# A change to a kernel

A Trainium2 kernel in raw Bass. Each change is traced through the code before it is run; then its result is given, and at the end why.

## The inputs

From the reference program:

~~~python
kernel_name = 'mk_adaln_d2_jaxref_r8_69e230'
~~~

The reference program's inputs, by name, type and shape:

~~~text
L0_attn_x: float32 [1, 2048, 128]
L0_attn_norm_w: float32 [128]
L0_attn_in_proj_w: float32 [512, 128]
L0_attn_conv_w: float32 [256, 1, 4]
L0_attn_conv_b: float32 [256]
L0_attn_x_proj_w: float32 [96, 256]
L0_attn_dt_proj_w: float32 [256, 64]
L0_attn_dt_proj_b: float32 [256]
L0_attn_A_log: float32 [256, 16]
L0_attn_D: float32 [256]
L0_attn_out_proj_w: float32 [128, 256]
L0_ffn_n1_w: float32 [128]
L0_ffn_n2_w: float32 [128]
L0_ffn_wq: float32 [128, 128]
L0_ffn_wk: float32 [128, 128]
L0_ffn_wv: float32 [128, 128]
L0_ffn_wo: float32 [128, 128]
L0_ffn_qn_w: float32 [8]
L0_ffn_kn_w: float32 [8]
L0_ffn_gate_w: float32 [4, 128]
L0_ffn_e0_up: float32 [256, 128]
L0_ffn_e0_down: float32 [128, 256]
L0_ffn_e1_w1: float32 [256, 128]
L0_ffn_e1_w2: float32 [256, 128]
L0_ffn_e1_down: float32 [128, 256]
L0_ffn_e2_l1: float32 [256, 128]
L0_ffn_e2_l2: float32 [256, 256]
L0_ffn_e2_l3: float32 [256, 256]
L0_ffn_e2_l4: float32 [128, 256]
L0_ffn_e3_down: float32 [128, 128]
L0_ffn_e3_up: float32 [256, 128]
L0_ffn_e3_out: float32 [128, 256]
L0_c: float32 [1, 128]
L0_wmod: float32 [128, 768]
L1_attn_encoder_query: float32 [8, 128, 16]
L1_attn_encoder_value: float32 [8, 128, 16]
L1_attn_mn_w1: float32 [128, 64]
L1_attn_mn_b1: float32 [64]
L1_attn_mn_w2: float32 [64, 128]
L1_attn_mn_b2: float32 [128]
L1_attn_base_metric: float32 [8, 16]
L1_attn_decoder: float32 [128, 128]
L1_attn_hebbian_U: float32 [8, 16, 4]
L1_attn_hebbian_V: float32 [8, 4, 16]
L1_ffn_w_gate: float32 [352, 128]
L1_ffn_w_up: float32 [352, 128]
L1_ffn_w_down: float32 [128, 352]
L1_c: float32 [1, 128]
L1_wmod: float32 [128, 768]
~~~

## The kernel

This version passes the check below. Parts that the changes do not touch are left out, as marked.

~~~python
from contextlib import ExitStack
import numpy as np
import concourse.bass as bass
from concourse import mybir
F32 = mybir.dt.float32
BF16 = mybir.dt.bfloat16
I32 = mybir.dt.int32
ALU = mybir.AluOpType
ACT = mybir.ActivationFunctionType
AX = mybir.AxisListType
P = 128
T = 2048
C = 128
NT = T // P
NCH = 4
CH = T // NCH
DI = 256
NST = 16
NCONV = 4
DTR = 64
XD = DTR + 2 * NST
TC = CH
HEADS = 16
HD = C // HEADS
GH = 4
NG = HEADS // GH
MZ = 32
# ... lines 28 to 39 left out
BQ = 32
# ... lines 41 to 51 left out
def weight_columns():
    packs = [
        [("c0", 1), ("c1", 1), ("wmod0", 768), ("wmod1", 768), ("ident", P), ("norm_w", 1)],
        [("in_proj", 2 * DI), ("conv_w", 8), ("conv_b", 2), ("x_proj", 2 * XD), ("dt_proj", DI),
# ... lines 56 to 80 left out
def adaln_layers_kernel(nc, x_dram, pack_dram, out_dram):
    cols, widths = weight_columns()
    ctx = ExitStack()
    with ctx:
# ... lines 85 to 87 left out
        def sem(name):
            if name not in sems:
                sems[name] = ctx.enter_context(nc.semaphore(name))
            return sems[name]
        ps = ctx.enter_context(nc.psum_tensor("ps", [P, 8 * 512], F32))
        def bank(n, width=512, at=0):
            return ps[:, n * 512 + at:n * 512 + at + width]
        packs = [sb(f"pack{n}", [P, w]) for n, w in enumerate(widths)]
        def w(name, lo=0, hi=None, rows=P):
            n, at, width = cols[name]
            return packs[n][0:rows, at + lo:at + (width if hi is None else hi)]
# ... lines 99 to 133 left out
        shift_dram = nc.dram_tensor("shift_dram", (3, HEADS, T), BF16).ap()
        ones_dram = nc.dram_tensor("ones_dram", (3, NH1, TP), BF16).ap()
        block = ctx.enter_context(nc.Block())
        A = Arena()
        xs = A.take([2, T + NCONV - 1])
# ... lines 139 to 141 left out
        du = A.take([2, T])
# ... lines 143 to 147 left out
        bc_parts = A.take([2, T], BF16)
# ... lines 149 to 156 left out
        def layernorm_stats(v, c):
# ... lines 158 to 165 left out
            v.tensor_scalar(var[:, 4 * c:4 * c + 4], mv[:, 4 * c:4 * c + 4, 1], 1e-5, None, ALU.add)\
                .then_inc(sem("var_ready"), 1)
        def layernorm_rows(v, chain, c, out, layer=None, shift=None):
# ... lines 169 to 175 left out
            if layer is not None and shift is not None:
# ... lines 177 to 179 left out
                i = v.tensor_tensor(o, o, mod[:, layer, shift, :].unsqueeze(1).to_broadcast([P, 4, C]), ALU.add)
# ... lines 181 to 190 left out
        def rms_rows_scalar(s, tag, c, tiles=range(4)):
# ... lines 192 to 194 left out
            for t in [4 * c + j for j in tiles]:
                s.activation(hn[:, t, :], h[:, t, :], ACT.Copy, scale=rms[:, t:t + 1]).then_inc(sem("rows_ready"), 1)
# ... lines 197 to 202 left out
        def rms_pool(g, tag, c, eps):
# ... lines 204 to 206 left out
            g.tensor_scalar(ms[:, rows], ms[:, rows], 1.0 / C, eps, ALU.mult, ALU.add).then_inc(sem("ms_ready"), 1)
# ... lines 208 to 215 left out
        def turn_scalar(s, tag, c, scale, bias=None, pad=0, at=None):
            s.wait_ge(sem("turned"), turn_count(tag, c))
            dst = hT[:, pad + c * CH:pad + (c + 1) * CH]
            b = bank(c if at is None else at)
            if bias is None:
                i = s.activation(dst, b, ACT.Copy, scale=scale)
            else:
                i = s.activation(dst, b, ACT.Identity, scale=scale, bias=bias)
            i.then_inc(sem("cols_ready"), 1)
        def turn_vector(v, tag, c, scale, at):
            v.wait_ge(sem("turned"), turn_count(tag, c))
            v.tensor_scalar(hT[:, c * CH:(c + 1) * CH], bank(at), scale, None, ALU.mult).then_inc(sem("cols_ready"), 1)
        def squares_vector(v, tag, c):
            n = NCH * ROOTS.index(tag) + c + 1
            v.wait_ge(sem("h_rows_ready"), n)
            for t in range(4 * c, 4 * c + 4):
                v.scalar_tensor_tensor(hn[:, t, :], h[:, t, :], 1.0, h[:, t, :], ALU.mult, ALU.mult,
                                       accum_out=ms[:, t:t + 1]).then_inc(sem("squares_ready"), 1)
        def rms_rows_vector(v, tag, c):
            n = NCH * ROOTS.index(tag) + c + 1
            v.wait_ge(sem("squares_ready"), 4 * n)
            v.wait_ge(sem("rms_ready"), n)
            for t in range(4 * c, 4 * c + 4):
                v.tensor_scalar(hn[:, t, :], h[:, t, :], rms[:, t:t + 1], None, ALU.mult).then_inc(sem("rows_ready"), 1)
        def turn_tensor(pe, tag, c, at=None):
            if tag == "o":
                pe.wait_ge(sem("attended"), NG * (c + 1))
            else:
                pe.wait_ge(sem("rows_ready"), NT * ROWS[tag] + 4 * (c + 1))
            for j in range(4):
                i = pe.transpose(bank(c if at is None else at, P, j * P), hn[:, 4 * c + j, :], ident)
            i.then_inc(sem("turned"), 1)
        ITS = NCH * NST
        B_BANK, C_BANK, DECAY_BANK, SUM_BANK, OUT_BANK = 0, 1, 3, 5, 7
        GATE_AT, X_AT, RSTD_AT, NORM_AT, SCALE_AT, SHIFT_AT = 0, 2, 4, 5, 7, 8
        SQUARES_AT, RMS_AT, ROWS_AT, TURN_AT, COLS_AT = 9, 11, 12, 13, 15
        ZEROS = 3 * HEADS * T // P // 2
        ONES = 3 * NH1 * TP // P // 2
        PAIR_OF_ONES = float(np.frombuffer(np.uint32(0x3F803F80).tobytes(), np.float32)[0])
        MOD_BANK = (0, 6)
        MOD_COLS = 400
        def modulation_vector(v, chain, l):
            v.wait_ge(sem("mod_rows_ready"), l + 1)
            if l == 1:
                v.wait_ge(sem("mod_cols_ready"), 1)
            for part in range(2):
                chain(v.tensor_copy(mod[:, l, 3 * part:3 * part + 3, :].rearrange("p a b -> p (a b)"),
                                    bank(MOD_BANK[l] + part, 384)))
            if l == 1:
                chain(v.tensor_copy(modT[:, 0:1], bank(MOD_BANK[1], 1, MOD_COLS)))
                chain(v.tensor_scalar(modT[:, 1:2], bank(MOD_BANK[1], 1, MOD_COLS + 1), 1.0, None, ALU.add))
            v.tensor_scalar(mod[:, l, 1, :], mod[:, l, 1, :], 1.0, None, ALU.add).then_inc(sem("mod_copied"), 1)
            v.wait_ge(sem("mod_copied"), l + 1)
            chain(v.tensor_scalar(mod[:, l, 4, :], mod[:, l, 4, :], 1.0, None, ALU.add))
        def gates_vector(v, chain, l):
            sign, size = silu_b[:, 0, :], silu_b[:, 1, :]
            for n in (2, 5):
                chain(v.tensor_scalar(sign, mod[:, l, n, :], 0.0, 2.0, ALU.is_ge, ALU.mult))
                chain(v.scalar_tensor_tensor(size, mod[:, l, n, :], -1.0, mod[:, l, n, :], ALU.mult, ALU.max))
                chain(v.tensor_scalar(size, size, 0.25, None, ALU.max))
                chain(v.tensor_scalar(sign, sign, -1.0, None, ALU.add))
                v.tensor_tensor(mod[:, l, n, :], sign, size, ALU.mult).then_inc(sem("gates_made"), 1)
                v.wait_ge(sem("gates_made"), 2 * l + (n + 1) // 3)
        def mamba_vector(v, chain):
            v.memset(mhalf[:, :], -0.5).then_inc(sem("mhalf_ready"), 1)
            v.memset(delta[:, 0, 0:ZEROS], 0.0).then_inc(sem("constants_made"), 1)
            v.memset(delta[:, 1, 0:ONES], PAIR_OF_ONES).then_inc(sem("constants_made"), 1)
            v.wait_ge(sem("silu_c_ready"), 1)
            for l in range(2):
                v.tensor_copy(silu_b[:, l, :], silu_c[:, l:l + 1].to_broadcast([P, P])).then_inc(sem("silu_b_ready"), 1)
            v.tensor_copy(identb[:, :], ident)
            v.wait_ge(sem("x_loaded"), 16)
            layernorm_stats(v, 0)
            modulation_vector(v, chain, 0)
            layernorm_stats(v, 1)
            for c in range(NCH):
                if c >= 1 and c + 1 < NCH:
                    layernorm_stats(v, c + 1)
                layernorm_rows(v, chain, c, h, 0, 0)
            modulation_vector(v, chain, 1)
            gates_vector(v, chain, 0)
            v.memset(xs[:, :, 0:NCONV - 1], 0.0).then_inc(sem("xs_pad"), 1)
            v.wait_ge(sem("xs_pad"), 1)
# ... lines 299 to 321 stand in the diff
                    .then_inc(sem("bc_parts_ready"), 1)
            def absolute(c):
                tok = slice(c * CH, (c + 1) * CH)
                v.wait_ge(sem("z_ready"), 2 * c + 2)
                v.scalar_tensor_tensor(du[:, :, tok], delta[:, :, tok], -1.0, delta[:, :, tok], ALU.mult,
                                       ALU.max).then_inc(sem("abs_ready"), 1)
            for c in range(NCH - 1):
                convolve(c)
            split_bc(0)
            convolve(NCH - 1)
            for c in range(1, NCH):
                split_bc(c)
                absolute(c - 1)
            absolute(NCH - 1)
            gates_vector(v, chain, 1)
            range_vector(v, chain)
            chain(v.tensor_reduce(silu_b[:, 1, 0:HEADS], ident.rearrange("p (h d) -> p h d", d=HD), AX.X, ALU.add))
            v.tensor_copy(head_ones.rearrange("p (h d) -> p h d", d=HD),
                          silu_b[:, 1, 0:HEADS].unsqueeze(2).to_broadcast([P, HEADS, HD])).then_inc(sem("head_ones_made"), 1)
            v.memset(eps_heads[:, :], 1.1920929e-07).then_inc(sem("head_ones_made"), 1)
            for c in range(NCH):
                tok = slice(c * CH, (c + 1) * CH)
                v.wait_ge(sem("log_ready"), c + 1)
                chain(v.scalar_tensor_tensor(delta[:, :, tok], delta[:, :, tok], 0.0, du[:, :, tok], ALU.max, ALU.add))
                v.tensor_tensor(du[:, :, tok], delta[:, :, tok], u[:, :, tok], ALU.mult).then_inc(sem("delta_ready"), 1)
            for it in range(ITS):
                c, n = it // NST, it % NST
                v.wait_ge(sem("inflow_ready"), it + 1)
                if it >= 2:
                    v.wait_ge(sem("read_ready"), it - 1)
                    v.wait_ge(sem("state_kept"), min(it - 1, ITS - NST))
                for hf in range(2):
                    v.wait_ge(sem("decay_ready"), 2 * it + hf + 1)
                    if c > 0 and hf == 0:
                        v.wait_ge(sem("state_kept"), NST * (c - 1) + n + 1)
                    first = 0.0 if c == 0 else state[:, n, hf:hf + 1]
                    v.tensor_tensor_scan(states[:, it % 2, hf, :], bank(DECAY_BANK + hf),
                                         inflow[:, it % 2, hf * TC:(hf + 1) * TC], first,
                                         ALU.mult, ALU.add).then_inc(sem("states_ready"), 1)
                v.wait_ge(sem("states_ready"), 2 * it + 2)
                v.wait_ge(sem("c_ready"), it + 1)
                if it >= 2:
                    v.wait_ge(sem("read_summed"), it - 1)
                v.tensor_tensor(read[:, it % 2, :].rearrange("p (a t) -> p a t", a=2), states[:, it % 2, :, :],
                                bank(C_BANK + it % 2).unsqueeze(1).to_broadcast([P, 2, TC]),
                                ALU.mult).then_inc(sem("read_ready"), 1)
                if c > 0:
                    finish_vector(v, chain, c - 1, n)
        def finish_vector(v, chain, c, n):
            tok = slice(c * CH, (c + 1) * CH)
            rows = slice(4 * c, 4 * c + 4)
            if n == GATE_AT:
                v.wait_ge(sem("read_summed"), NST * (c + 1))
                for hf in range(2):
                    v.tensor_tensor(gate_s[:, hf, tok], bank(SUM_BANK + hf), gate_s[:, hf, tok],
                                    ALU.mult).then_inc(sem("gated_ready"), 1)
            if n == X_AT:
                v.wait_ge(sem("mamba_out_ready"), c + 1)
                po = bank(OUT_BANK).rearrange("p (t c) -> p t c", c=C)
                v.wait_ge(sem("x_gated"), c + 1)
                chain(v.tensor_tensor(x[:, rows, :], po, x[:, rows, :], ALU.add))
                layernorm_stats(v, c)
            if n == NORM_AT:
                layernorm_rows(v, chain, c, h, 0, 3 if c == NCH - 1 else None)
        def mamba_scalar(s, chain):
            s.wait_ge(sem("pack0_loaded"), 16)
            s.activation(silu_c[:, :], w("c0", 0, 2), ACT.Silu).then_inc(sem("silu_c_ready"), 1)
            for k in range(3):
                idc = w("ident", 32 * k, 32 * k + 32)[32 * k:32 * k + 32, :]
                s.activation(bc_sel[32 * k:32 * k + 32, :, :], idc.unsqueeze(2).to_broadcast([32, 32, P]), ACT.Copy)\
                    .then_inc(sem("bc_sel_ready"), 1)
            s.wait_ge(sem("pack1_loaded"), 16)
            for hf in range(2):
                s.activation(d_diag[:, hf, :], ident, ACT.Copy, scale=w("D", hf, hf + 1)).then_inc(sem("bc_sel_ready"), 1)
            s.wait_ge(sem("constants_stored"), 32)
            for c in range(NCH + 1):
                if c < NCH:
                    squares_scalar(s, "a", c)
                if c > 0:
                    rms_rows_scalar(s, "a", c - 1)
                    turn_scalar(s, "a", c - 1, w("norm_w"), at=(c - 1) % 2)
                if c > 1:
                    inproj_scalar(s, c - 2)
            inner_scalar(s, 0)
            inproj_scalar(s, NCH - 1)
            for c in range(1, NCH + 2):
                if c < NCH:
                    inner_scalar(s, c)
                if c <= NCH:
                    low_scalar(s, c - 1)
                if c >= 2:
                    z_scalar(s, c - 2)
            s.activation(neg_a[:, :], w("A_log"), ACT.Exp).then_inc(sem("exp_a_ready"), 1)
            s.wait_ge(sem("exp_a_ready"), 1)
            chain(s.mul(neg_a[:, :], neg_a[:, :], -1.0))
            for c in range(NCH):
                tok = slice(c * CH, (c + 1) * CH)
                s.wait_ge(sem("abs_ready"), c + 1)
                s.activation(du[:, :, tok], du[:, :, tok], ACT.Exp, scale=-1.0).then_inc(sem("exp_ready"), 1)
            for c in range(NCH):
                tok = slice(c * CH, (c + 1) * CH)
                s.wait_ge(sem("exp_ready"), c + 1)
                s.activation(du[:, :, tok], du[:, :, tok], ACT.Ln, bias=1.0).then_inc(sem("log_ready"), 1)
            def copy_b(it):
                s.wait_ge(sem("b_ready"), it + 1)
                if it >= 2:
                    s.wait_ge(sem("inflow_ready"), it - 1)
                s.activation(b_wide[:, it % 2, :], bank(B_BANK), ACT.Copy).then_inc(sem("b_wide_ready"), 1)
            s.wait_ge(sem("pack2_loaded"), 16)
            s.wait_ge(sem("delta_ready"), 1)
            copy_b(0)
            copy_b(1)
            for it in range(ITS):
                c, n = it // NST, it % NST
                tok = slice(c * TC, (c + 1) * TC)
                if n == 0:
                    s.wait_ge(sem("delta_ready"), c + 1)
                for hf in range(2):
                    if it >= 1:
                        s.wait_ge(sem("states_ready"), 2 * (it - 1) + hf + 1)
                    s.activation(bank(DECAY_BANK + hf), delta[:, hf, tok], ACT.Exp,
                                 scale=neg_a[:, NST * hf + n:NST * hf + n + 1]).then_inc(sem("decay_ready"), 1)
                if 0 < it <= ITS - NST:
                    keep_state(s, it - 1)
                if it + 2 < ITS:
                    copy_b(it + 2)
                if c > 0:
                    finish_scalar(s, c - 1, n)
                if c == NCH - 1:
                    part_scalar(s, n)
                if c >= 2:
                    prepare_scalar(s, c - 2, n)
        def keep_state(s, it):
            s.wait_ge(sem("states_ready"), 2 * it + 2)
            s.activation(state[:, it % NST, :], states[:, it % 2, :, TC - 1], ACT.Copy)\
                .then_inc(sem("state_kept"), 1)
        def finish_scalar(s, c, n):
            for half in range(2):
                if n == SQUARES_AT + half:
                    squares_scalar(s, "b", c, range(2 * half, 2 * half + 2))
                if n == ROWS_AT + half:
                    rms_rows_scalar(s, "b", c, range(2 * half, 2 * half + 2))
            if n == COLS_AT:
                turn_scalar(s, "b", c, w("n1"), at=OUT_BANK)
# ... lines 466 to 472 stand in the diff
            return 2 + (4 * c + m) % 6
        def inproj_scalar(s, c):
            if c == 0:
                s.wait_ge(sem("xs_pad"), 1)
            for m in range(4):
# ... lines 478 to 483 stand in the diff
                        .then_inc(sem("gate_ready"), 1)
# ... lines 485 to 490 stand in the diff
            for hf in range(2):
                s.wait_ge(sem("dt_ready"), 2 * c + hf + 1)
                s.activation(delta[:, hf, tok], bank(2 + hf), ACT.Identity, bias=w("dt_b", hf, hf + 1))\
                    .then_inc(sem("z_ready"), 1)
        def mamba_tensor(pe):
            pe.wait_ge(sem("pack0_loaded"), 16)
            for l in range(2):
                pe.wait_ge(sem("silu_b_ready"), l + 1)
                for part in range(2):
                    i = pe.matmul(bank(MOD_BANK[l] + part, 384), silu_b[:, l, :],
                                  w(f"wmod{l}", 384 * part, 384 * part + 384),
                                  start=True, stop=True)
                i.then_inc(sem("mod_rows_ready"), 1)
            for n in range(2):
                i = pe.matmul(bank(MOD_BANK[1], 1, MOD_COLS + n), w("wmod1", C * n, C * n + C), silu_c[:, 1:2],
                              start=True, stop=True)
            i.then_inc(sem("mod_cols_ready"), 1)
            pe.wait_ge(sem("pack1_loaded"), 16)
            pe.wait_ge(sem("mod_copied"), 1)
            def project(c):
                pe.wait_ge(sem("u_ready"), 2 * c + 2)
                if c >= 2:
                    pe.wait_ge(sem("dt_low_ready"), c - 1)
                    pe.wait_ge(sem("bc_parts_ready"), c - 1)
                for hf in range(2):
                    i = pe.matmul(bank(c % 2)[0:XD, :], w("x_proj", XD * hf, XD * hf + XD), u[:, hf, c * CH:(c + 1) * CH],
                                  start=hf == 0, stop=hf == 1)
                i.then_inc(sem("xdbl_ready"), 1)
            def into(c):
                cols_ready(pe, "a", c + 1)
                for m in range(4):
                    k = 4 * c + m
                    if k == 4:
                        pe.wait_ge(sem("mod_copied"), 2)
                    if k >= 6:
                        last_c, last_m = (k - 6) // 4, (k - 6) % 4
                        if last_m < 2:
                            pe.wait_ge(sem(f"xs_ready{last_m}"), last_c + 1)
                        else:
                            pe.wait_ge(sem("gate_ready"), 2 * last_c + last_m - 1)
                    pe.matmul(bank(inproj_bank(c, m)), w("in_proj", P * m, P * m + P), hT[:, c * CH:(c + 1) * CH],
                              start=True, stop=True).then_inc(sem("inproj_ready"), 1)
            def turn(c):
                if c >= 2:
                    cols_ready(pe, "a", c - 1)
                turn_tensor(pe, "a", c, at=c % 2)
            def step_size(c):
                pe.wait_ge(sem("dt_low_ready"), c + 1)
                for hf in range(2):
                    if c == 0:
                        pe.wait_ge(sem("gate_ready"), 2 * NCH)
                        pe.wait_ge(sem("xs_ready1"), NCH)
                    else:
                        pe.wait_ge(sem("z_ready"), 2 * (c - 1) + hf + 1)
                    pe.matmul(bank(2 + hf), w("dt_proj", P * hf, P * hf + P, rows=DTR),
                              dt_low[0:DTR, c * CH:(c + 1) * CH], start=True, stop=True).then_inc(sem("dt_ready"), 1)
            turn(0)
            turn(1)
            into(0)
            turn(2)
            into(1)
            turn(3)
            into(2)
            cols_ready(pe, "a")
            project(0)
            into(3)
            for c in range(NCH):
                if c + 1 < NCH:
                    project(c + 1)
                step_size(c)
            pe.wait_ge(sem("z_ready"), 2 * NCH)
            pe.wait_ge(sem("bc_parts_ready"), NCH)
            pe.wait_ge(sem("bc_stacked"), 2 * NCH)
            pe.wait_ge(sem("bc_sel_ready"), 5)
            def widen(it, which):
                if it >= ITS:
                    return
                c, n = it // NST, it % NST
                if which == 0 and it >= 1:
                    pe.wait_ge(sem("b_wide_ready"), it)
                if which == 1 and it >= 2:
                    pe.wait_ge(sem("read_ready"), it - 1)
                dst = bank(B_BANK) if which == 0 else bank(C_BANK + it % 2)
                pe.matmul(dst, bc_sel[0:3 * 2 * NST, NST * which + n, :], bc_stack[0:3 * 2 * NST, c * TC:(c + 1) * TC],
                          start=True, stop=True).then_inc(sem(("b_ready", "c_ready")[which]), 1)
            def accumulate(it):
                c, n = it // NST, it % NST
                pe.wait_ge(sem("read_ready"), it + 1)
                if n == 0 and c > 0:
                    pe.wait_ge(sem("gated_ready"), 2 * c)
                if n == 0:
                    for hf in range(2):
                        pe.matmul(bank(SUM_BANK + hf), d_diag[:, hf, :], u[:, hf, c * TC:(c + 1) * TC],
                                  start=True, stop=False)
                for hf in range(2):
                    i = pe.matmul(bank(SUM_BANK + hf), ident, read[:, it % 2, hf * TC:(hf + 1) * TC],
                                  start=False, stop=n == NST - 1)
                i.then_inc(sem("read_summed"), 1)
                if c > 0:
                    finish_tensor(pe, c - 1, n)
                if c >= 2:
                    prepare_tensor(pe, c - 2, n)
            widen(0, 0)
            widen(0, 1)
            widen(1, 0)
            for it in range(ITS):
                widen(it + 1, 1)
                widen(it + 2, 0)
                if it > 0:
                    accumulate(it - 1)
            accumulate(ITS - 1)
        def finish_tensor(pe, c, n):
            if n == GATE_AT:
                pe.wait_ge(sem("gated_ready"), 2 * c + 2)
                pe.wait_ge(sem("gate_applied"), 1)
                if c > 0:
                    cols_ready(pe, "b", c)
                for t in range(4 * c, 4 * c + 4):
                    for hf in range(2):
                        i = pe.matmul(bank(OUT_BANK, P, (t % 4) * P), gate_s[:, hf, t * P:(t + 1) * P],
                                      w("out_proj", C * hf, C * hf + C), start=hf == 0, stop=hf == 1)
                i.then_inc(sem("mamba_out_ready"), 1)
            if n == TURN_AT:
                if c >= 1:
                    pe.wait_ge(sem("slot_read"), SLOTS_OF * c)
                turn_tensor(pe, "b", c, at=OUT_BANK)
        def mamba_pool(g):
            g.wait_ge(sem("mhalf_ready"), 1)
            rstd_pool(g, 0)
            rstd_pool(g, 1)
            for c in range(NCH):
                if c >= 1 and c + 1 < NCH:
                    rstd_pool(g, c + 1)
                rms_pool(g, "a", c, 1e-5)
            for c in range(NCH):
                tok = slice(c * CH, (c + 1) * CH)
                g.wait_ge(sem("bc_parts_ready"), c + 1)
                for k in range(2):
# ... lines 629 to 635 stand in the diff
                    g.wait_ge(sem("delta_ready"), c + 1)
                g.wait_ge(sem("b_wide_ready"), it + 1)
                if it >= 2:
                    g.wait_ge(sem("states_ready"), 2 * (it - 1))
                g.tensor_tensor(inflow[:, it % 2, :].rearrange("p (a t) -> p a t", a=2), du[:, :, c * TC:(c + 1) * TC],
                                b_wide[:, it % 2, :].unsqueeze(1).to_broadcast([P, 2, TC]), ALU.mult)\
                    .then_inc(sem("inflow_ready"), 1)
                if c == 0:
                    gate_first_pool(g, n)
                else:
                    finish_pool(g, c - 1, n)
                if c == 1 and n < 2:
                    clear_pool(g, n)
                if c == NCH - 1:
                    part_pool(g, n)
            g.wait_ge(sem("gated_ready"), 2 * NCH)
            g.wait_ge(sem("read_summed"), ITS)
            for c in range(2, NCH):
                clear_pool(g, c)
            rstd_pool(g, NCH - 1)
            rms_pool(g, "b", NCH - 1, 1.1920929e-07)
        def gate_first_pool(g, n):
            gate = mod[:, 0, 2, :].unsqueeze(1)
            if n == 2:
                g.wait_ge(sem("gates_made"), 1)
                out_proj = w("out_proj").rearrange("p (a b) -> p a b", a=2)
                g.tensor_tensor(out_proj, out_proj, gate.to_broadcast([P, 2, C]), ALU.mult).then_inc(sem("gate_applied"), 1)
            if n >= 4 and n < 4 + 2 * NCH:
                c = (n - 4) // 2
                rows = slice(4 * c, 4 * c + 4)
                if n % 2 == 0:
                    g.tensor_tensor(hn[:, rows, :], h[:, rows, :], gate.to_broadcast([P, 4, C]), ALU.mult)\
                        .then_inc(sem("gate_applied"), 1)
                else:
                    g.wait_ge(sem("gate_applied"), c + 2)
                    g.tensor_tensor(x[:, rows, :], x[:, rows, :], hn[:, rows, :], ALU.add).then_inc(sem("x_gated"), 1)
        def finish_pool(g, c, n):
            o = h[:, 4 * c:4 * c + 4, :]
            if n == RSTD_AT:
                rstd_pool(g, c)
            if n == SCALE_AT:
                g.wait_ge(sem("centred"), NT + 4 * (c + 1))
                g.tensor_tensor(o, o, mod[:, 0, 4, :].unsqueeze(1).to_broadcast([P, 4, C]), ALU.mult)\
                    .then_inc(sem("gate_applied"), 1)
            if n == SHIFT_AT:
                g.wait_ge(sem("gate_applied"), NCH + 1 + c + 1)
                g.tensor_tensor(o, o, mod[:, 0, 3, :].unsqueeze(1).to_broadcast([P, 4, C]), ALU.add)\
                    .then_inc(sem("h_rows_ready"), 1)
            if n == RMS_AT:
                rms_pool(g, "b", c, 1.1920929e-07)
        def load_pack(sp, n):
            sp.dma_start(packs[n][:, :], pack_dram[n]).then_inc(sem(f"pack{n}_loaded"), 16)
        def mamba_sync(sp):
            sp.dma_start(packs[0][:, :], pack_dram[0]).then_inc(sem("pack0_loaded"), 16)
            sp.dma_start(x[:, :, :], x_dram.rearrange("(t p) c -> p t c", p=P)).then_inc(sem("x_loaded"), 16)
            for n in range(1, 3):
                load_pack(sp, n)
                if n == 1:
                    sp.wait_ge(sem("constants_made"), 2)
                    for dram, half, words in ((shift_dram, 0, ZEROS), (ones_dram, 1, ONES)):
                        sp.dma_start(dram.rearrange("s h t -> (s h t)").rearrange("(p a) -> p a", p=P),
                                     delta[:, half, 0:words].bitcast(BF16)).then_inc(sem("constants_stored"), 16)
        def words(space, at, shape, dt=F32):
            n = int(np.prod(shape)) // (2 if dt == BF16 else 1)
            a = space[:, at:at + n]
            if dt == BF16:
                a = a.bitcast(BF16)
            if len(shape) == 2:
                return a.rearrange("p (a b) -> p a b", a=shape[0])
            return a.rearrange("p (a b c) -> p a b c", a=shape[0], b=shape[1])
        trib = sb("trib", [P, P], BF16)
        eps_heads = sb("eps_heads", [P, 1])
        head_ones = silu_b[:, 0, :]
        keep = arena[:, ARENA - P:ARENA]
        B = Arena()
        B.at = 4102
        probs = B.take([4, 2, CH])
        acc_sb = B.take([2, CH])
        rden = B.take([16])
        k_stack = [words(arena, at, [SLOTS, CH], BF16) for at in (0, 2048, 12294, 14342)]
# ... lines 716 to 723 left out
        parts_dram = [nc.dram_tensor(n, (3, C, T), BF16).ap() for n in ("q_parts_dram", "k_parts_dram")]
# ... lines 725 to 740 left out
        def copy_values(engine, c):
            slot_ready(engine, c, 4)
            engine.wait_ge(sem("vp_cleared"), 2 * (c + 1))
            dst = vp[c][:, :, 0:HEADS * (HD + 1)].rearrange("p t (h d) -> p t h d", d=HD + 1)[:, :, :, 0:HD]
            return dst, bank(TURN_BANK).rearrange("p (t h d) -> p t h d", t=4, d=HD)
        def roots_scalar(s, c, last):
            r = roots[c][:, :, :].rearrange("p a b -> p (a b)")
            s.wait_ge(sem("head_ones_made"), 2)
            if last is None:
                chain_ln = s.activation(r, r, ACT.Ln, scale=1.0 / HD, bias=eps_heads[:, :])
                chain_ln.then_inc(sem("qk_logs"), 2)
            else:
                s.activation(roots[c][:, 0, :], roots[c][:, 0, :], ACT.Ln, scale=1.0 / HD, bias=eps_heads[:, :])\
                    .then_inc(sem("qk_logs"), 1)
                s.activation(roots[c][:, 1, :], last, ACT.Ln, scale=1.0 / HD, bias=eps_heads[:, :])\
                    .then_inc(sem("slot_read"), 1)
        def exps_scalar(s, c):
            r = roots[c][:, :, :].rearrange("p a b -> p (a b)")
            s.activation(r, r, ACT.Exp, scale=-0.5).then_inc(sem("qk_root"), 1)
        def prepare_scalar(s, c, n):
            b = bank(TURN_BANK)
            for side in range(2):
                if n == 5 + 4 * side:
# ... lines 764 to 767 left out
                    s.activation(heads[c][:, side, :], b, ACT.Copy, scale=w(("qn", "kn")[side])).then_inc(sem("slot_read"), 1)
            if n == 7:
                slot_ready(s, c, 1)
                s.activation(roots[c][:, 0, :], b, ACT.Copy).then_inc(sem("slot_read"), 1)
# ... lines 772 to 775 left out
            if n == 13:
                dst, src = copy_values(s, c)
                s.activation(dst, src, ACT.Copy).then_inc(sem("slot_read"), 1)
# ... lines 779 to 782 left out
        def part_scalar(s, n):
            x0 = heads[0][:, :, :]
            if n == 3:
                s.wait_ge(sem("qk_unit"), 2)
                s.activation(parts[:, :, 0, :], x0, ACT.Copy).then_inc(sem("qk_high"), 1)
            if n == 8:
                s.wait_ge(sem("qk_rest"), 2)
                s.activation(parts[:, :, 1, :], x0, ACT.Copy).then_inc(sem("qk_high"), 1)
# ... lines 791 to 823 left out
        def slot_vector(v, chain, c, slot):
            slot_ready(v, c, slot)
            side = slot // 2
            if slot == 4:
                dst, src = copy_values(v, c)
                v.tensor_copy(dst, src).then_inc(sem("slot_read"), 1)
# ... lines 830 to 876 left out
        def attend_vector(v, chain, wide):
# ... lines 878 to 893 left out
            def attended(n):
# ... lines 895 to 898 left out
                dst = hn[:, 4 * qc:4 * qc + 4, GH * HD * g:GH * HD * (g + 1)].rearrange("p t (j d) -> p t j d", d=HD)
                v.tensor_tensor(dst, bank(TURN_BANK).rearrange("p (t j d) -> p t j d", t=4, j=GH)[:, :, :, 0:HD],
# ... lines 901 to 947 left out
        def add_attended(v, c):
            v.wait_ge(sem("wo_ready"), c + 1)
            dst = h[:, 4 * c:4 * c + 4, MZ:C]
            v.tensor_tensor(dst, dst, bank(TURN_BANK, 4 * MC).rearrange("p (t c) -> p t c", c=MC), ALU.add)\
# ... lines 952 to 1010 left out
        def attention_scalar(s, chain):
            s.wait_ge(sem("read_summed"), NST * (NCH - 1) + 1)
            for n, (qc, g, kt) in enumerate(units):
# ... lines 1014 to 1020 left out
                for pair in range(2):
# ... lines 1022 to 1026 left out
                    s.activation(probs[:, k % 4, :, q0:CH], b[:, :, q0:CH], ACT.Exp, scale=HD ** -0.5)\
# ... lines 1028 to 1138 left out
        def load_rows(sp, side, c, stack, name):
            tok = slice(c * CH, (c + 1) * CH)
            for n, combo in enumerate(COMBOS):
                src = parts_dram[side][combo[side]].rearrange("(s j d) t -> j d s t", j=2, d=HD)
                for j in range(2):
                    at = HB * j + HD * n
                    sp.dma_start(stack[at:at + HD, :, :], src[j][:, :, tok]).then_inc(sem(name), 16)
        def load_shifts(sp, c, name):
            src = shift_dram.rearrange("s (a j) t -> j s a t", j=2)
            for j in range(2):
                at = HB * j + KSC
                sp.dma_start(q_stack[c][at:at + 3, :, :], src[j][:, :, c * CH:(c + 1) * CH]).then_inc(sem(name), 16)
# ... lines 1151 to 1157 left out
        def attend_sync(sp, wide):
            for c in range(NCH):
                sp.wait_ge(sem("qk_parts_ready"), 2 * (c + 1))
                tok = slice(c * CH, (c + 1) * CH)
                for side in range(2):
                    sp.dma_start(parts_dram[side][:, :, tok].rearrange("s c t -> c s t"), parts[:, side, :, :])\
# ... lines 1164 to 1218 left out
        def route_choose_vector(v, chain, c):
# ... lines 1220 to 1222 left out
            chain(v.tensor_reduce(row_sum[:, rows], r, AX.X, ALU.add))
# ... lines 1224 to 1231 left out
            chain(v.tensor_tensor(be, be, ti, ALU.add))
            chain(v.tensor_reduce(e, be, AX.X, ALU.add))
            chain(v.scalar_tensor_tensor(e, e, 1.5, r, ALU.is_lt, ALU.mult))
            chain(v.tensor_reduce(row_sum[:, rows], e, AX.X, ALU.add))
            chain(v.tensor_scalar(row_sum[:, rows], row_sum[:, rows], 1e-8, None, ALU.add))
            chain(v.reciprocal(row_max[:, rows], row_sum[:, rows]))
            chain(v.tensor_tensor(e, e, per_row(row_max, rows), ALU.mult))
        def moe_vector(v, chain):
            for c in range(NCH):
# ... lines 1241 to 1246 left out
                v.scalar_tensor_tensor(o, t, 1.0, pair, ALU.add, ALU.mult).then_inc(sem("gated_steps"), 1)
# ... lines 1248 to 1257 left out
                for d, (e, _, _, _) in enumerate(downs):
# ... lines 1259 to 1262 left out
                    for j in range(4):
                        t = 4 * c + j
                        i = v.scalar_tensor_tensor(h[:, t, MZ:C], bank(6 + n % 2, MC, j * MC), expert_w[:, t, e:e + 1],
                                                   h[:, t, MZ:C], ALU.mult, ALU.add)
# ... lines 1267 to 1271 left out
                chain(v.tensor_tensor(x[:, rows, :], x[:, rows, :], h[:, rows, :], ALU.add))
# ... lines 1273 to 1275 left out
        def moe_scalar(s, chain):
            for c in range(NCH):
                for j, (_, _, out) in enumerate(steps):
# ... lines 1279 to 1286 left out
                    dst = hid[out][:, c % 2, :, :].rearrange("p a b -> p (a b)")
                    if j == 3:
                        s.activation(dst, pair, ACT.Tanh, scale=0.5).then_inc(sem("hidden_steps"), 1)
                    else:
                        s.activation(dst, pair, ACT.Gelu).then_inc(sem("hidden_steps"), 1)
# ... lines 1292 to 1311 left out
        def moe_tensor(pe):
            pe.wait_ge(sem("pack3_loaded"), 16)
            for c in range(NCH):
                tok = slice(c * CH, (c + 1) * CH)
                cols_ready(pe, "m", c + 1)
                for j, (src, weight, out) in enumerate(steps):
# ... lines 1318 to 1320 left out
                    if src is not None:
                        made = [n for n, st in enumerate(steps) if st[2] == src][0]
                        wait_hidden(pe, c, made)
                    nk = 1 if src is None else blocks_of(src)
                    nb = blocks_of(out)
                    for b in range(nb):
                        for kb in range(nk):
                            rhs = hT[:, tok] if src is None else hid[src][:, c % 2, kb, :]
# ... lines 1329 to 1385 left out
        def window_vector(v, chain):
# ... lines 1387 to 1395 left out
            for c in range(NCH):
                q = q_T[:, PAD + c * CH:PAD + (c + 1) * CH]
                v.wait_ge(sem("q_cols"), c + 1)
                v.tensor_reduce(sums[:, 0, c:c + 1], q, AX.X, ALU.add).then_inc(sem("q_summed"), 1)
                v.tensor_reduce(sums[:, 1, c:c + 1], q.rearrange("p (t k) -> p t k", k=8)[:, :, 0], AX.X, ALU.add)\
                    .then_inc(sem("q_summed"), 1)
            v.wait_ge(sem("q_summed"), 2 * NCH)
            chain(v.tensor_reduce(sig[:, 0:2], sums[:, :, :], AX.X, ALU.add))
            chain(v.tensor_scalar(sig[:, 2:3], sig[:, 0:1], 1.0 / T, None, ALU.mult))
            v.scalar_tensor_tensor(sig[:, 3:4], sig[:, 1:2], 0.5 / (T // 8), sig[:, 2:3], ALU.mult, ALU.add)\
                .then_inc(sem("sig_ready"), 1)
            v.wait_ge(sem("metric_products"), 3)
            chain(v.tensor_scalar(small[:, 0:1], bank(5, 1), w("mn_b2"), 0.1, ALU.add, ALU.mult))
            chain(v.tensor_tensor(small[:, 0:1], small[:, 0:1], w("base"), ALU.add))
# ... lines 1410 to 1412 left out
            chain(v.scalar_tensor_tensor(small[:, 3:4], small[:, 0:1], 0.0, small[:, 2:3], ALU.max, ALU.add))
# ... lines 1414 to 1424 left out
            for b in range(NBT):
# ... lines 1426 to 1473 left out
                chain(v.tensor_scalar(w_sum[:, :], w_sum[:, :], 1e-8, None, ALU.add))
# ... lines 1475 to 1480 left out
        def window_out(v, chain, b):
# ... lines 1482 to 1493 left out
            if b % 2 == 1 and 0 <= c < NCH:
                v.wait_ge(sem("decoded"), c + 1)
                rows = slice(4 * c, 4 * c + 4)
                chain(v.tensor_tensor(x[:, rows, :], bank(6 + c % 2).rearrange("p (t c) -> p t c", c=C), x[:, rows, :], ALU.add))
# ... lines 1498 to 1518 left out
        def gather(v, chain, b):
# ... lines 1520 to 1522 left out
            dst = ctx_T[:, 256 * b:256 * b + 256].rearrange("p (k q) -> p k q", q=BQ)
            src = bank(4 + b % 2).rearrange("p (k j q) -> p k j q", j=2, q=BQ)
            for j in range(2):
                v.scalar_tensor_tensor(dst, src[:, :, j, :], w("parity", j, j + 1), dst, ALU.mult, ALU.add)\
                    .then_inc(sem("contexts_used"), 1)
                v.wait_ge(sem("contexts_used"), 2 * b + j + 1)
        def window_scalar(s, chain):
# ... lines 1530 to 1548 left out
            s.activation(heb_m[:, :], bank(5, C), ACT.Copy).then_inc(sem("metric_steps"), 1)
            s.wait_ge(sem("mn_abs_ready"), 1)
            chain(s.activation(small[:, 1:2], small[:, 1:2], ACT.Exp, scale=-1.0))
# ... lines 1552 to 1554 left out
            for k in range(NH1):
                s.activation(query_norm[:, k % 4, (k // 4) * WK:(k // 4 + 1) * WK],
                             hsel_m[:, k:k + 1].to_broadcast([P, WK]), ACT.Copy).then_inc(sem("norm_weights_made"), 1)
            copy_values(range(FIRST_VALUES // 2, FIRST_VALUES))
            s.wait_ge(sem("band_ready"), 3)
            def copy_near(b):
                for g in range(4):
# ... lines 1562 to 1566 left out
                    s.activation(near[:, b % 2, tiles, :].rearrange("p a b -> p (a b)"),
                                 bank(g % 2, 4 * WK), ACT.Copy).then_inc(sem("near_copied"), 1)
                    s.activation(weight[b % 2][:, tiles, :].rearrange("p a b -> p (a b)"),
                                 bank(g % 2, 4 * WK), ACT.Relu, scale=-1.0).then_inc(sem("gaps_copied"), 1)
            def closeness(b):
# ... lines 1572 to 1574 left out
                s.activation(o, o, ACT.Exp, scale=-1.0).then_inc(sem("closeness_ready"), 1)
# ... lines 1576 to 1579 left out
            s.activation(ctx_T[:, :], ctx_T[:, :], ACT.Exp, scale=-0.5).then_inc(sem("q_norm_root"), 1)
# ... lines 1581 to 1583 left out
            for c in range(NCH):
                s.wait_ge(sem("heb_made"), c + 1)
                i = s.activation(ctx_T[:, c * CH:(c + 1) * CH], bank(4 + c), ACT.Copy)
            i.then_inc(sem("heb_ready"), 1)
            def scale_queries(b):
                s.wait_ge(sem("near_made"), 4 * (b - 1))
                for k in range(NH1):
                    s.activation(scaled[:, b % 2, k, :], q_T[:, PAD + b * BATCH:PAD + (b + 1) * BATCH], ACT.Copy,
                                 scale=hsel_2m[:, k:k + 1]).then_inc(sem("queries_scaled"), 1)
            for b in range(NBT):
                if b + 2 < NBT:
                    scale_queries(b + 2)
                for g in range(4):
# ... lines 1597 to 1600 left out
                    s.activation(w_T[0:WK, k % 2, :], bank(2 + k % 2)[0:WK, :], ACT.Copy).then_inc(sem("w_T_ready"), 1)
# ... lines 1602 to 1733 left out
        def quantise(v, chain, src, dst, t, scratch):
            nb = src.shape[1] // FB
            src3, dst3 = (a.rearrange("p (b k) -> p b k", k=FB) for a in (src, dst))
# ... lines 1737 to 1742 left out
            chain(v.tensor_scalar(t.bitcast(I32), dst.bitcast(I32), 0x7F800000, None, ALU.bitwise_and))
            chain(v.tensor_scalar(t, t, 1.0, 1.5 * 2.0 ** 22, ALU.max, ALU.mult))
            chain(v.tensor_tensor(dst, dst, t, ALU.add))
            chain(v.tensor_tensor(dst, dst, t, ALU.subtract))
# ... lines 1747 to 1759 left out
        def round_mid(v, chain, c):
# ... lines 1761 to 1764 left out
            chain(v.scalar_tensor_tensor(m, t, FINEST * GRID, m, ALU.max, ALU.add))
# ... lines 1766 to 1769 left out
        def steps_scalar(s, c):
            m = mid[:, FQ * c:FQ * (c + 1), :].rearrange("p t f -> p (t f)")
            s.wait_ge(sem("mid_passes"), MID_SCALED[c])
            s.activation(grid_step[:, c % 2, :], m, ACT.Abs, scale=GRID).then_inc(sem("steps_ready"), 1)
# ... lines 1774 to 1782 left out
        def fp4_input(v, chain, c):
            layernorm_rows(v, chain, c, h, 1, 3)
            src, dst = (a[:, 4 * c:4 * c + 4, :].rearrange("p t c -> p (t c)") for a in (h, hn))
            quantise(v, chain, src, dst, w_tmp[:, 0:4 * C], w_scratch).then_inc(sem("rows_ready"), 4)
# ... lines 1787 to 1800 left out
        def add_out(v, chain, c):
            v.wait_ge(sem("down_made"), FQ * (c + 1))
            rows = slice(4 * c, 4 * c + 4)
            v.tensor_tensor(x[:, rows, :], bank(6 + c % 2).rearrange("p (t c) -> p t c", c=C), x[:, rows, :],
                            ALU.add).then_inc(sem("x_final"), 1)
        E_BANK = 4
        def fp4_scalar(s, chain):
            for n in range(2):
                s.wait_ge(sem("w_turned"), n + 1)
                s.activation(wq_T[:, n * FI:(n + 1) * FI], bank(4 + n, FI), ACT.Copy).then_inc(sem("w_T_copied"), 1)
# ... lines 1811 to 1822 left out
        def gate_up_scalar(s, c):
            if c >= 2:
                s.wait_ge(sem("mid_passes"), MID_SCALED[c - 2])
            for t in range(FQ * c, FQ * (c + 1)):
                s.wait_ge(sem("gate_up_made"), t + 1)
                s.activation(mid[:, t, :], bank(2 * (t % 2), FI), ACT.Silu)
                s.activation(up[:, c % 2, (t % FQ) * FI:(t % FQ + 1) * FI], bank(2 * (t % 2) + 1, FI), ACT.Copy)\
                    .then_inc(sem("gate_up_copied"), 1)
        def turn_mid(s, c):
            for t in range(FQ * c, FQ * (c + 1)):
# ... lines 1833 to 1835 left out
                s.activation(mid_T[:, t % 2, :], bank(4 + t % 2, 3 * P), ACT.Copy).then_inc(sem("mid_T_ready"), 1)
# ... lines 1837 to 1926 left out
def packed(inputs):
# ... lines 1928 to 1946 left out
    put("conv_w", halves(g["L0_attn_conv_w"][:, 0, :]))
# ... lines 1948 to 2010 left out
~~~

## The check

Each version is built for the chip and then run in the instruction-level simulator with its race detector on. The run must end, and the outputs must be finite and agree with the reference within bounds. A version can fail by a data race, a semaphore race, a deadlock, NaN or inf, wrong values, a read of memory that it has not written, or a refusal by the build. The simulator fills memory that was never written with NaN and refuses most reads of bytes that still belong to an earlier tile.

## Change 1, to the kernel above

~~~diff
--- before.py
+++ after.py
@@ -299,23 +299,20 @@
             v.wait_ge(sem("pack1_loaded"), 16)
             conv = du
             def convolve(c):
-                for k in range(NCONV):
+                for k in range(NCONV - 1):
                     for hf in range(2):
                         cw = w("conv_w", NCONV * hf + k, NCONV * hf + k + 1)
                         src = xs[:, hf, c * CH + k:(c + 1) * CH + k]
                         dst = conv[:, hf, c * CH:(c + 1) * CH]
                         if k == 0:
                             v.wait_ge(sem(f"xs_ready{hf}"), c + 1)
-                            v.tensor_scalar(dst, src, cw, None, ALU.mult).then_inc(sem("conv_steps"), 1)
                         else:
-                            v.wait_ge(sem("conv_steps"), 2 * NCONV * c + 2 * (k - 1) + hf + 1)
-                            v.scalar_tensor_tensor(dst, src, cw, dst, ALU.mult, ALU.add).then_inc(sem("conv_steps"), 1)
+                            v.wait_ge(sem("conv_steps"), 2 * (NCONV - 1) * c + 2 * (k - 1) + hf + 1)
+                        v.scalar_tensor_tensor(dst, src, cw, dst, ALU.mult, ALU.add).then_inc(sem("conv_steps"), 1)
             def split_bc(c):
                 low = slice(DTR, XD)
                 tok = slice(c * CH, (c + 1) * CH)
-                v.wait_ge(sem("xdbl_ready"), c + 1)
-                i = v.tensor_copy(bc_parts[low, 0, tok], bank(c % 2)[low, :])
-                chain(i)
+                v.wait_ge(sem("dt_low_ready"), c + 1)
                 chain(v.tensor_tensor(bc_rest[low, tok], bank(c % 2)[low, :], bc_parts[low, 0, tok], ALU.subtract))
                 chain(v.tensor_copy(bc_parts[low, 1, tok], bc_rest[low, tok]))
                 v.tensor_tensor(bc_stack[low, tok], bc_rest[low, tok], bc_parts[low, 1, tok], ALU.subtract)\
@@ -466,7 +463,7 @@
         def inner_scalar(s, c):
             tok = slice(c * CH, (c + 1) * CH)
             for hf in range(2):
-                s.wait_ge(sem("conv_steps"), 2 * NCONV * c + 2 * (NCONV - 1) + hf + 1)
+                s.wait_ge(sem("conv_steps"), 2 * (NCONV - 1) * c + 2 * (NCONV - 2) + hf + 1)
                 s.activation(u[:, hf, tok], du[:, hf, tok], ACT.Silu, bias=w("conv_b", hf, hf + 1))\
                     .then_inc(sem("u_ready"), 1)
         def inproj_bank(c, m):
@@ -478,6 +475,9 @@
                 s.wait_ge(sem("inproj_ready"), 4 * c + m + 1)
                 if m < 2:
                     at = NCONV - 1 + c * CH
+                    tap = NCONV * m + NCONV - 1
+                    s.activation(du[:, m, c * CH:(c + 1) * CH], bank(inproj_bank(c, m)), ACT.Copy,
+                                 scale=w("conv_w", tap, tap + 1))
                     s.activation(xs[:, m, at:at + CH], bank(inproj_bank(c, m)), ACT.Copy).then_inc(sem(f"xs_ready{m}"), 1)
                 else:
                     s.activation(gate_s[:, m - 2, c * CH:(c + 1) * CH], bank(inproj_bank(c, m)), ACT.Silu)\
@@ -485,6 +485,7 @@
         def low_scalar(s, c):
             tok = slice(c * CH, (c + 1) * CH)
             s.wait_ge(sem("xdbl_ready"), c + 1)
+            s.activation(bc_parts[DTR:XD, 0, tok], bank(c % 2)[DTR:XD, :], ACT.Copy)
             s.activation(dt_low[0:DTR, tok], bank(c % 2)[0:DTR, :], ACT.Copy).then_inc(sem("dt_low_ready"), 1)
         def z_scalar(s, c):
             tok = slice(c * CH, (c + 1) * CH)
@@ -629,7 +630,7 @@
                     g.tensor_copy(bc_stack[32 * k:32 * k + 32, tok], bc_parts[DTR:XD, k, tok])\
                         .then_inc(sem("bc_stacked"), 1)
                     g.wait_ge(sem("bc_stacked"), 2 * c + k + 1)
-            g.wait_ge(sem("conv_steps"), 2 * NCONV * NCH)
+            g.wait_ge(sem("conv_steps"), 2 * (NCONV - 1) * NCH)
             for it in range(ITS):
                 c, n = it // NST, it % NST
                 if n == 0:
~~~

### Trace

**Step 1. The hunks.**
- `convolve`: the loop drops from 4 taps to 3. Every tap is now `scalar_tensor_tensor(dst, src, cw, dst, ...)`. It touches `xs`, `du` and `conv_steps`.
- `split_bc`: the vector copy of the bank into `bc_parts[low, 0, tok]` and its `chain` are gone. The wait moves from `xdbl_ready` to `dt_low_ready`.
- `inner_scalar`: new `conv_steps` threshold.
- `inproj_scalar`: for m < 2, a new Copy from `bank(inproj_bank(c, m))` to `du[:, m, chunk]`, scaled by one `conv_w` column, with no increment.
- `low_scalar`: a new Copy from `bank(c % 2)[64:96]` to `bc_parts[64:96, 0, tok]`, with no increment.
- `mamba_pool`: the `conv_steps` total changes.

**Step 2. Is the tap moved to ScalarE the right one?**
The old k=3 read `xs[:, hf, c*512+3 : (c+1)*512+3]`. `xs` is written at `at = NCONV - 1 + c * CH` = 3 + 512c, so the k=3 source is exactly chunk c of the inproj result, which is what the bank holds. The weight column was `NCONV*hf+3`, and is now `tap = NCONV * m + NCONV - 1`: column 3 for m=0 and column 7 for m=1. The old code read the same columns. `du` now starts as w3·x[t], and taps 0, 1 and 2 add into it. The sum has the same four terms in another order, an fp32 rounding difference only.

**Step 3. Operands of the new inproj Copy.**
The input is fp32 PSUM and the output is SBUF `du`, taken as `A.take([2, T])` like the fp32 `xs`. The scale is a [P, 1] column, the form `turn_scalar` uses. ScalarE reads PSUM and writes SBUF legally. `conv_w` lies in pack 1, and ScalarE passes `s.wait_ge(sem("pack1_loaded"), 16)` before its first inproj. The weight has been loaded.

**Step 4. Does VectorE see the `du` write?**
The Copy to `du` has no increment. The following Copy to `xs` increments `xs_ready{m}`. The Trainium skill's PSUM page says engine-attached updates fire on completion and that the ScalarE queue is strict FIFO. The `xs` Copy therefore completes after the `du` Copy. Vector k=0 waits for `xs_ready{hf}` ≥ c+1 before reading `dst`. For c=0, hf=1 that is `xs_ready1` ≥ 1, raised after `du[:, 1, 0:512]`. For c=3 it is ≥ 4, after chunk 3. `gate_up_scalar` has the same shape (one bare activation, then one that increments), but FIFO completion is what orders this pair.

**Step 5. `conv_steps` arithmetic.**
Increment number is 6c + 2k + hf + 1.
- c=0: k=0 gives 1, 2; k=1 gives 3, 4; k=2 gives 5, 6.
- The wait at k=1, hf=0 is 1, and at k=2, hf=1 it is 4: each is the previous tap of the same half.
- c=2, k=1, hf=1: the wait is 12+0+2 = 14, and k=0, hf=1 was number 14.
- `inner_scalar`: 6c + 4 + hf + 1 gives 5, 6 for c=0 and 23, 24 for c=3, the last tap of each half.
- Pool: 2·3·4 = 24, the full total.

All increments come from VectorE in order. The counts agree.

**Step 6. Could the early ScalarE write to `du` meet another user?**
`inproj_scalar(c)` writes chunk c only. The first printed users of chunk c are the taps (after `xs_ready`), `inner_scalar(c)` (after `conv_steps`), and `absolute(c)` after `z_ready` ≥ 2c+2, which ScalarE raises after its `inner_scalar(c)`. While `inproj_scalar(3)` writes 1536..2047, VectorE works on chunks up to 2. The constants are staged in `delta`, not `du`. Arena lines 139 to 147 are partly left out; the printed takes show no overlap with `du`.

The `xs` reads of tap 2 end at index (c+1)·512+1, and the next chunk is written from (c+1)·512+3, so no overlap appears there. Left padding 0..2 comes from the vector memset, which VectorE itself waits for through `xs_pad`.

**Step 7. PSUM reuse in inproj.**
`into` waits for `xs_ready{last_m}` before rewriting a bank. k=6 reuses the bank of k=0 and waits for `xs_ready0` ≥ 1, raised after both reads. k=12 waits for the gate at c=1, m=2, which is unaffected. Both new reads are covered.

**Step 8. `split_bc` and `bc_parts`.**
`low_scalar(c)` waits for `xdbl_ready` ≥ c+1, copies rows 64..95, then copies rows 0..63 and increments `dt_low_ready`. VectorE waits for `dt_low_ready` ≥ c+1, then subtracts `bc_parts[low, 0]` from the bank. By FIFO completion the bf16 part has landed. The output starts at partition 64 in SBUF, where narrow writes carry no PSUM restriction. The residual uses the stored bf16 value, so the three-part split stays consistent.

Pool reads part 0 after `bc_parts_ready` ≥ c+1, which VectorE raises after its own wait, so ScalarE's write is ordered transitively. `project(c)` for c ≥ 2 waits for `dt_low_ready` ≥ c-1 and `bc_parts_ready` ≥ c-1. At c=2 both are ≥ 1, covering every reader of bank 0. ScalarE and VectorE reads of the bank are now serialized, so no collision arises.

**Step 9. Does the later wait close a cycle?**
VectorE runs convolve 0, 1, 2, split 0, convolve 3, split 1, absolute 0, and so on.
ScalarE runs inproj 0, 1, 2, inner 0, inproj 3, inner 1, low 0, inner 2, low 1, z 0, inner 3, low 2, z 1, low 3, z 2, z 3.
- split 0 needs low 0, which needs inner 1 (convolve 1, done) and inproj 3. PE `into(3)` follows `project(0)`, needing u from inner 0 and banks released by inproj 1 and 2. All arrive.
- inner 2 needs convolve 2, before split 0.
- inner 3 needs convolve 3, after split 0, and low 0 is already past.
- split 1 needs low 1, which needs `project(1)` and `u_ready` 4 from inner 1.
- low 2 needs `project(2)`: `bc_parts_ready` ≥ 1 from split 0, and `u_ready` 6.
- low 3 needs `project(3)`: `u_ready` 8 and `bc_parts_ready` ≥ 2 from split 1. Before it, z 1 needs `step_size(1)`, which follows `project(2)` and precedes `project(3)`.
- split 3 needs low 3, and absolute 2 needs z 2, after `step_size(2)`.

No cycle forms.

**Step 10. The removed `chain`.**
`chain(i)` ordered the vector copy before the subtract. Its writer is now ScalarE and the `dt_low_ready` wait takes over. The remaining vector chain is intact. The body of `chain` is left out, and every other printed use passes one instruction, so no fixed count is visible.

**Step 11. Weighing.**
No fault follows from the printed lines. The riskiest new access is VectorE's read of `du` at k=0, written by a bare ScalarE Copy. `v.wait_ge(sem(f"xs_ready{hf}"), c + 1)` closes it together with ScalarE's in-order completion. Residual risks are a hidden arena alias, and rounding reaching routing or quantisation decisions. The forecast is a pass.

Verdict before the run: it passes the check (chance of passing: 88 in 100).

### Result

The version passed the check. It also gave the right result on a Trainium2 chip.

## Why change 1 passed

A near version deadlocked:

~~~text
DeadlockException: Deadlock detected!
simulate(): machine quiescent with 44 timeline(s) still parked — deadlock:
  core 0 I-16331: parked on SemWait { wait: SyncWait { sync_type: semaphore, id: 120, ant_name: Some("conv_steps"), wait_mode: sem_ge_imm, wait_value: Some(32), wait_reg: None }, receive_overhead_ns: 8 }
  core 0 I-16677: parked on SemWait { wait: SyncWait { sync_type: semaphore, id: 146, ant_name: Some("qk_parts_ready"), wait_mode: sem_ge_imm, wait_value: Some(2), wait_reg: None }, receive_overhead_ns: 0 }
[cut]
~~~

From that version to this one:

~~~diff
--- before.py
+++ after.py
@@ -631,5 +631,5 @@
                         .then_inc(sem("bc_stacked"), 1)
                     g.wait_ge(sem("bc_stacked"), 2 * c + k + 1)
-            g.wait_ge(sem("conv_steps"), 2 * NCONV * NCH)
+            g.wait_ge(sem("conv_steps"), 2 * (NCONV - 1) * NCH)
             for it in range(ITS):
                 c, n = it // NST, it % NST
~~~

The easiest place to break was the count of `conv_steps`. `for k in range(NCONV - 1)` leaves 3 taps, 2 halves and 4 chunks, so VectorE raises the semaphore 24 times, where the passing kernel before the change raised it 32 times.

Pool's wait has to shrink with it, and `g.wait_ge(sem("conv_steps"), 2 * (NCONV - 1) * NCH)` asks for exactly 24. The near version kept `2 * NCONV * NCH`, which is 32. Its message shows I-16331 parked on `conv_steps` with `wait_value: Some(32)`, a value never reached. The parked wait on `qk_parts_ready` is likely downstream: without Pool's `inflow_ready` the scan on VectorE cannot start.

`inner_scalar` was rescaled as well: its waits run from 5 and 6 to 23 and 24, the last tap of each half.

The seed of `du` is the other risk. ScalarE writes it without an increment, and the next Copy raises `xs_ready{m}`, which VectorE waits for. The PSUM page of the Trainium skill gives ScalarE a strict FIFO queue and says engine-attached updates fire on completion.

The deciding rule comes from the code: a threshold must not exceed the increments that are issued. The message confirms it.

The trace in hindsight. The forecast was right. Step 5 decided it: the Pool total 2·3·4 = 24 equals the increments, and the near version's 32 shows what a missed threshold costs. The c=2 check also recounts, 12+0+2 = 14. Steps 2, 7, 8 and 9 agree with the code on columns, banks, thresholds and queue order.

Step 6 rested on left-out lines of the arena, and step 10 on the unseen body of `chain`. The pass settles those doubts, and the rounding doubt of step 11, for the check. The stated correct result on the chip supports them there.

To carry over. When a change removes iterations that increment a semaphore, recompute every threshold on that semaphore in all engines, including a final total in an engine whose work the change does not otherwise touch.
